# A change to a kernel

A Trainium2 kernel in raw Bass. Each change is traced through the code before it is run; then its result is given, and at the end why.

## The inputs

From the reference program:

~~~python
kernel_name = 'mk_dlrm_tower_d1_rec_r8_17b2c2'
~~~

The reference program's inputs, by name, type and shape:

~~~text
dense_ctx: float32 [2048, 16]
ids: int32 [2048, 32]
tbl_0: float32 [1000, 64]
tbl_1: float32 [125000, 64]
tbl_2: float32 [12500, 64]
tbl_3: float32 [1250, 64]
tbl_4: float32 [12500, 64]
tbl_5: float32 [125000, 64]
tbl_6: float32 [1000, 64]
tbl_7: float32 [12500, 64]
tbl_8: float32 [125000, 64]
tbl_9: float32 [1000, 64]
tbl_10: float32 [1000, 64]
tbl_11: float32 [1250, 64]
tbl_12: float32 [12500, 64]
tbl_13: float32 [12500, 64]
tbl_14: float32 [1250, 64]
tbl_15: float32 [1000, 64]
tbl_16: float32 [1250, 64]
tbl_17: float32 [12500, 64]
tbl_18: float32 [1250, 64]
tbl_19: float32 [12500, 64]
tbl_20: float32 [1000, 64]
tbl_21: float32 [1000, 64]
tbl_22: float32 [1000, 64]
tbl_23: float32 [12500, 64]
tbl_24: float32 [1250, 64]
tbl_25: float32 [1250, 64]
tbl_26: float32 [1250, 64]
tbl_27: float32 [1000, 64]
tbl_28: float32 [1250, 64]
tbl_29: float32 [1000, 64]
tbl_30: float32 [1000, 64]
tbl_31: float32 [1000, 64]
W_top1: float32 [512, 512]
b_top1: float32 [512]
W_top2: float32 [512, 256]
b_top2: float32 [256]
W_top3: float32 [256, 1]
L0_rec_kernel: float32 [64, 496, 64]
~~~

## The kernel

This version passes the check below.

~~~python
from contextlib import ExitStack
import concourse.bass as bass
from concourse import mybir
ALU = mybir.AluOpType
ACT = mybir.ActivationFunctionType
AX_X = mybir.AxisListType.X
F32 = mybir.dt.float32
I32 = mybir.dt.int32
U32 = mybir.dt.uint32
P = 128
BANK = 512
GF = 8
GS = GF // 2
T_RING = 3
SHARED_RING = 6
TURNED_RING = 8
BURST = 4
SUM_LAG = 5
LAST_SUM_LAG = 2
QUAD = 32
ORDER = ("first second",
         "turned0 cross0 turned0 cross0 first second",
         "turned0 cross1 turned0 turned1 cross0 turned1 turned0 turned1 first second",
         "turned0 cross1 turned2 turned0 cross1 turned2 cross0 turned1 turned2 turned0 cross1 turned2 first second")
PAUSE_AFTER = 4
EVAC_LEAD_0 = 2
EVAC_LEAD = 1
LAYER_LEAD = 1
DVE_SHARE = {"cross": 7, "first": 7, "second": 7}
LAST_SHARE = {30: 9, 31: 11}
K_LEAD = 3
TR_STEP = (-4, -2, 4, 15)
Z_STEP = 6
MLP_STEP = {("l1", 0): (1, 11), ("l1", 1): (1, 17), ("l1", 2): (1, 21), ("l1", 3): (2, 2),
            ("l2", 0): (2, 11), ("l2", 1): (2, 18), ("l3", 0): (2, 23)}
LAST_STEP = {("l1", 0): (1, 10), ("l1", 1): (1, 13), ("l1", 2): (1, 16), ("l1", 3): (1, 18),
             ("l2", 0): (1, 21), ("l2", 1): (1, 23), ("l3", 0): (1, 26)}
def plan(fields):
    slots = []
    for h in range(fields // GF):
        f = [GF * h + x for x in range(GF)]
        n = 0
        for word in ORDER[h].split():
            if word[:-1] in ("cross", "turned"):
                kind, g, a = word[:-1], int(word[-1]), n // h
                new, old = f[2 * a:2 * a + 2], [GF * g + x for x in range(GF)]
                n += 1
                if kind == "cross":
                    slots.append(((kind, g, h, a), [[(new[x], j) for j in old] for x in (0, 1)]))
                else:
                    slots.append(((kind, g, h, a), [[(i, j) for i in old[x::2] for j in new] for x in (0, 1)]))
            elif word == "first":
                slots.append(((word, h, h, GS - 1), [[(i, j) for i in (f[x], f[x + 2]) for j in f[4:8]] for x in (0, 1)]))
            else:
                slots.append(((word, h, h, GS - 1),
                              [[(f[i + 4 * k], f[j + 4 * k]) for k in (0, 1) for i, j in ((2, 1), (0, 2), (0, 3))],
                               [(f[i + 4 * k], f[j + 4 * k]) for k in (0, 1) for i, j in ((1, 0), (3, 1), (3, 2))]]))
    return slots
def bank_of(kind, x):
    return 1 - x if kind == "second" else x
def placed(kind, halves):
    return halves[1] + halves[0] if kind == "second" else halves[0] + halves[1]
def runs(pairs):
    out = []
    for m, (i, _) in enumerate(pairs):
        if out and out[-1][0] == i:
            out[-1][2] += 1
        else:
            out.append([i, m, 1])
    return out
def z_columns(slots):
    at, k, columns = 0, 0, []
    for (kind, *_), halves in slots:
        n = len(halves[0]) + len(halves[1])
        if kind == "turned":
            columns.append([2 * P + q % 2 * P + q // 2 * QUAD + 2 * k + j for q in range(n // 2) for j in (0, 1)])
            k += 1
        else:
            columns.append(list(range(at, at + n)))
            at += n
    return columns, list(range(at, 2 * P))
def dlrm_tower(nc, dense, ids, tables, W1, b1, W2, b2, W3, KT, out):
    B, DC = dense.shape
    NF = len(tables)
    D = tables[0].shape[1]
    H1, H2 = W2.shape
    TILES = B // P
    NP = NF * (NF - 1) // 2
    GROUPS = NF // GF
    KC = W1.shape[0] // P
    M1, M2 = H1 // P, H2 // P
    SLOTS = plan(NF)
    NS = len(SLOTS)
    SIZE = [len(halves[0]) + len(halves[1]) for _, halves in SLOTS]
    K_AT = [sum(SIZE[:s]) for s in range(NS)]
    UPRIGHT = [s for s in range(NS) if SLOTS[s][0][0] != "turned"]
    TURNED = [s for s in range(NS) if SLOTS[s][0][0] == "turned"]
    Z_COLUMNS, DENSE_AT = z_columns(SLOTS)
    ZB = KC - 2
    assert sum(SIZE) == NP and NP + DC == KC * P and KC == 4 and 2 * D == P and TILES % 2 == 0
    assert sorted(sum(Z_COLUMNS, DENSE_AT)) == list(range(KC * P))
    assert 2 * len(TURNED) == QUAD and len(TURNED) % BURST == 0 and len(UPRIGHT) % 2 == 0 and SHARED_RING % 2 == 0
    FIRST_BLOCK = 1 + max(n for n, s in enumerate(UPRIGHT) if Z_COLUMNS[s][0] < P)
    STEPS = TILES * NS
    first_right = [min(s for s, (k, _) in enumerate(SLOTS) if k[2] == g) for g in range(GROUPS)]
    first_own = [min(s for s, (k, _) in enumerate(SLOTS) if k[1] == k[2] == g) for g in range(GROUPS)]
    pairs = [{(min(x), max(x)) for half in halves for x in half} for _, halves in SLOTS]
    assert len(set().union(*pairs)) == NP
    last_right = [max(s for s, (k, _) in enumerate(SLOTS) if k[2] == g) for g in range(GROUPS)]
    MLPS = [(0,)] + [(2 * x - 1, 2 * x) for x in range(1, TILES // 2)] + [(TILES - 1,)]
    MLP_OF = {t: x for x, tiles in enumerate(MLPS) for t in tiles}
    REDUCES = [[tuple(UPRIGHT[n:n + 2]) for n in range(0, len(UPRIGHT), 2)] for t in range(TILES)]
    REDUCES[-1][-1:] = [(s,) for s in UPRIGHT[-2:]]
    def reduces_of(n):
        t, n = divmod(n, len(UPRIGHT))
        return sum(map(len, REDUCES[:t])) + sum(UPRIGHT.index(some[0]) < n for some in (REDUCES[t] if t < TILES else []))
    upright_at = {(t, s): len(UPRIGHT) * t + n for t in range(TILES) for n, s in enumerate(UPRIGHT)}
    turned_at = {(t, s): len(TURNED) * t + n for t in range(TILES) for n, s in enumerate(TURNED)}
    bursts = len(TURNED) // BURST
    burst_at = {NS * t + TURNED[BURST * n + BURST - 1] + (LAST_SUM_LAG if t == TILES - 1 else SUM_LAG): (t, n)
                for t in range(TILES) for n in range(bursts)}
    assert len(burst_at) == TILES * bursts
    evac_at = {NS * t + TURNED[-1] + SUM_LAG: t for t in range(TILES - 1)}
    STACKS = GROUPS * GS
    UNITS = [[range(0, GS), *(range(x, x + 1) for x in range(GS, STACKS))]]
    UNITS += [[range(GS * g, GS * g + GS) for g in range(GROUPS)]] * (TILES - 1)
    def unit_of(t, stack):
        return next(n for n, unit in enumerate(UNITS[t]) if stack in unit)
    turns = []
    for n, unit in enumerate(UNITS[0]):
        g, a = unit[0] // GS, unit[0] % GS
        turns.append((first_right[g] + g * a - 1, "tr", 0, n))
    for t in range(1, TILES):
        for g in range(GROUPS):
            turns.append((NS * t + TR_STEP[g], "tr", t, g))
    for t in range(TILES - 1):
        turns.append((NS * (t + 1) + Z_STEP, "z", t, 0))
    turns.sort(key=lambda x: x[0])
    turn_at = {use[1:]: n for n, use in enumerate(turns)}
    assert all(turn_at["z", t, 0] < turn_at["z", t + 1, 0] for t in range(TILES - 2))
    ring = []
    for at in range(-1, STEPS):
        if at >= 0:
            ring.append(at)
        ring += [-1 - n for n, use in enumerate(turns) if use[0] == at]
    place_in_ring = {x: n for n, x in enumerate(ring)}
    assert len(ring) == STEPS + len(turns) and ring[-3:] == [STEPS - 3, STEPS - 2, STEPS - 1]
    uses = []
    for x, tiles in enumerate(MLPS[:-1]):
        for (what, m), at in (LAST_STEP if tiles[-1] == TILES - 2 else MLP_STEP).items():
            uses.append((NS * (tiles[-1] + at[0]) + at[1], what, x, m))
    uses.sort(key=lambda x: x[0])
    ordinal = {use[1:]: n for n, use in enumerate(uses)}
    for x, tiles in enumerate(MLPS[:-1]):
        order = [ordinal["l1", x, m] for m in range(M1)] + [ordinal["l2", x, m] for m in range(M2)] + [ordinal["l3", x, 0]]
        assert order == sorted(order) and (x == 0 or ordinal["l2", x - 1, M2 - 1] < ordinal["l1", x, 0])
        assert uses[order[0]][0] > turns[turn_at["z", tiles[-1], 0]][0]
    turns_by, uses_by = {}, {}
    for n, (at, *use) in enumerate(turns):
        turns_by.setdefault(at, []).append((n, *use))
    for n, (at, *use) in enumerate(uses):
        uses_by.setdefault(at, []).append((n, *use))
    ctx = ExitStack()
    with ctx:
        def sb(name, shape, dt):
            return ctx.enter_context(nc.sbuf_tensor(name, shape, dt))
        def sem(name):
            return ctx.enter_context(nc.semaphore(name))
        kst = sb("kst", [P, NP * D // 2], F32)
        E = sb("E", [P, 2, NF, D], F32)
        eT = sb("eT", [P, 2, NF // 2, P], F32)
        prod = sb("prod", [P, SHARED_RING, 2 * BANK], F32)
        prod_t = sb("prod_t", [P, TURNED_RING, 2 * BANK], F32)
        z = sb("z", [P, 2, ZB * P], F32)
        zT = sb("zT", [P, 2, KC, 2 * P], F32)
        h1T = sb("h1T", [P, M1, 2 * P], F32)
        h2T = sb("h2T", [P, M2, 2 * P], F32)
        w1 = sb("w1", [P, KC, H1], F32)
        w2 = sb("w2", [P, M1, H2], F32)
        w3 = sb("w3", [P, M2], F32)
        b1c = sb("b1c", [P, M1], F32)
        b2c = sb("b2c", [P, M2], F32)
        ident = sb("ident", [P, P], F32)
        ones = sb("ones", [P, 2 * QUAD - 2], F32)
        idx = sb("idx", [P, TILES, NF], I32)
        y = sb("y", [1, 2, 2 * P], F32)
        pause = sb("pause", [P, BANK], F32)
        T = ctx.enter_context(nc.psum_tensor("T", [P, T_RING, 2 * BANK], F32))
        psE = ctx.enter_context(nc.psum_tensor("psE", [P, BANK], F32))
        psZ = ctx.enter_context(nc.psum_tensor("psZ", [P, BANK], F32))
        idx_first = sem("idx_first")
        idx_rest = sem("idx_rest")
        gathered_0 = [sem(f"gathered_0_{x}") for x in range(STACKS)]
        gathered = [[sem(f"gathered{u}_{g}") for g in range(GROUPS)] for u in range(2)]
        dense_in = [sem(f"dense_in{u}") for u in range(2)]
        weights_in = sem("weights_in")
        k_in = [sem(f"k_in{s}") for s in range(NS)]
        ident_0 = sem("ident_0")
        ident_1 = sem("ident_1")
        ones_0 = sem("ones_0")
        ones_1 = sem("ones_1")
        paused = sem("paused")
        turn_done = sem("turn_done")
        turn_out = sem("turn_out")
        layer_done = sem("layer_done")
        layer_out = sem("layer_out")
        t_ready = sem("t_ready")
        mult_done = sem("mult_done")
        dve_reduced = sem("dve_reduced")
        act_reduced = sem("act_reduced")
        summed = sem("summed")
        z_block_out = sem("z_block_out")
        tail_pe = sem("tail_pe")
        tail_act = sem("tail_act")
        tail_dve = sem("tail_dve")
        y_out = [sem(f"y_out{u}") for u in range(2)]
        def share(t, s):
            return LAST_SHARE.get(s, DVE_SHARE[SLOTS[s][0][0]]) if t == TILES - 1 else DVE_SHARE[SLOTS[s][0][0]]
        ends = [T[:, x % T_RING, BANK * y:BANK * y + P] for x in range(len(ring) - 3, len(ring)) for y in (0, 1)]
        Z_OUT, L1_OUT = (ends[0], ends[4]), (psE[:, 0:P], ends[1], ends[2], ends[3])
        L2_OUT, L3_OUT = (ends[5], psZ[:, 0:P]), ends[0]
        LAST_ZT = (len(MLPS) - 1) % 2
        def k_cols(s):
            return slice(K_AT[s] * D // 2, (K_AT[s] + SIZE[s]) * D // 2)
        def place(t, s):
            return prod[:, upright_at[t, s] % SHARED_RING, :]
        def place_turned(t, s):
            return prod_t[:, turned_at[t, s] % TURNED_RING, :]
        def s_ring(t, s):
            return place_in_ring[NS * t + s] % T_RING
        def halves_of(n, blocks):
            at = place_in_ring[-1 - n] % T_RING
            return T[:, at, :].rearrange("p (x c) -> p x c", x=2)[:, :, 0:blocks * D].rearrange("p x (k b) -> p k x b", b=D)
        block = ctx.enter_context(nc.Block())
        @block.sync
        def _(sp):
            def load_k(s):
                sp.dma_start(kst[:, k_cols(s)], KT[:, k_cols(s)]).then_inc(k_in[s], 16)
            def load_dense(t):
                to = z[:, t % 2, DENSE_AT[0]:DENSE_AT[0] + DC]
                sp.dma_start(to, dense[bass.ts(t, P), :]).then_inc(dense_in[t % 2], 16)
            def store_y(x):
                start, size = MLPS[x][0] * P, len(MLPS[x]) * P
                sp.dma_start(out[:, start:start + size], y[:, x % 2, 0:size]).then_inc(y_out[x % 2], 16)
            sp.dma_start(idx[:, 0, :], ids[0:P, :]).then_inc(idx_first, 16)
            for s in range(NS):
                stack = GS * SLOTS[s][0][2] + SLOTS[s][0][3] - K_LEAD
                if SLOTS[s][0][2] > 0 and (stack < 0 or SLOTS[s][0][2:] != SLOTS[s - 1][0][2:]):
                    sp.wait_ge(gathered_0[max(0, stack)], 16 * 2)
                load_k(s)
                if s == first_own[1]:
                    sp.dma_start(idx[:, 1:TILES, :], ids[P:B, :].rearrange("(t p) f -> p t f", p=P)).then_inc(idx_rest, 16)
            load_dense(0)
            load_dense(1)
            sp.wait_ge(gathered_0[STACKS - 1], 16 * 2)
            sp.dma_start(w1[:, :, :], W1.rearrange("(k p) m -> p k m", p=P)).then_inc(weights_in, 16)
            sp.dma_start(w2[:, :, :], W2.rearrange("(k p) m -> p k m", p=P)).then_inc(weights_in, 16)
            sp.dma_start(w3[:, :], W3).then_inc(weights_in, 16)
            sp.dma_start(b1c[:, :], b1).then_inc(weights_in, 16)
            sp.dma_start(b2c[:, :], b2).then_inc(weights_in, 16)
            for t in range(TILES):
                if t >= 1 and t + 1 < TILES:
                    sp.wait_ge(turn_done, turn_at["z", t - 1, 0] + 1)
                    load_dense(t + 1)
                for x, tiles in enumerate(MLPS[:-1]):
                    if NS * t <= uses[ordinal["l3", x, 0]][0] < NS * (t + 1):
                        sp.wait_ge(layer_out, ordinal["l3", x, 0] + 1)
                        store_y(x)
            sp.wait_ge(tail_act, 6)
            store_y(len(MLPS) - 1)
            for u in range(2):
                sp.wait_ge(y_out[u], 16 * len(MLPS[u::2]))
        @block.gpsimd
        def _(pool):
            def gather(t, f):
                u, g = t % 2, f // GF
                if t == 0 and f == 0:
                    pool.wait_ge(idx_first, 16)
                if t == 1 and f == 0:
                    pool.wait_ge(idx_rest, 16)
                if t >= 1 and NS * (t - 1) + f > 0:
                    pool.wait_ge(mult_done, NS * (t - 1) + f)
                nc.gpsimd.indirect_dma_start(
                    out=E[:, u, f, :], out_offset=None, in_=tables[f],
                    in_offset=bass.IndirectOffsetOnAxis(ap=idx[:, t, f:f + 1].bitcast(U32), axis=0),
                ).then_inc(gathered[u][g] if t else gathered_0[f // 2], 16)
            def keep_apart(n):
                if n > 0:
                    pool.wait_ge(paused, n)
                nc.gpsimd.memset(pause[:, :], 0.0).then_inc(paused, 1)
            nc.gpsimd.memset(ident[:, :], 0.0).then_inc(ident_0, 1)
            for f in range(GF):
                gather(0, f)
                if f % PAUSE_AFTER == PAUSE_AFTER - 1:
                    keep_apart(f // PAUSE_AFTER)
            pool.wait_ge(ident_0, 1)
            nc.gpsimd.affine_select(out=ident[:, :], in_=ident[:, :], compare_op=ALU.not_equal, fill=1.0,
                                    base=0, pattern=[[-1, P]], channel_multiplier=1).then_inc(ident_1, 1)
            for f in range(GF, NF):
                gather(0, f)
                if f % PAUSE_AFTER == PAUSE_AFTER - 1:
                    keep_apart(f // PAUSE_AFTER)
            for t in range(1, TILES):
                for f in range(NF):
                    gather(t, f)
        @block.scalar
        def _(act):
            def empty(n, what, t, m):
                act.wait_ge(turn_done, n + 1)
                if what == "tr":
                    unit = UNITS[t][m]
                    to = eT[:, t % 2, unit[0]:unit[-1] + 1, :]
                else:
                    at = MLPS[MLP_OF[t]].index(t) * P
                    to = zT[:, MLP_OF[t] % 2, 0:ZB, at:at + P]
                blocks = len(unit) if what == "tr" else ZB
                nc.scalar.activation(to.rearrange("p k (x b) -> p k x b", b=D), halves_of(n, blocks), ACT.Copy).then_inc(turn_out, 1)
            def evacuate(n, what, x, m):
                act.wait_ge(layer_done, n + 1)
                size = len(MLPS[x]) * P
                if what == "l1":
                    last = nc.scalar.activation(h1T[:, m, 0:size], psE[:, 0:size], ACT.Relu, bias=b1c[:, m:m + 1])
                elif what == "l2":
                    last = nc.scalar.activation(h2T[:, m, 0:size], psE[:, 0:size], ACT.Relu, bias=b2c[:, m:m + 1])
                else:
                    if x >= 2:
                        act.wait_ge(y_out[x % 2], 16 * (x // 2))
                    last = nc.scalar.activation(y[:, x % 2, 0:size], psE[0:1, 0:size], ACT.Copy)
                last.then_inc(layer_out, 1)
            def evacuate_block(t):
                at = MLPS[MLP_OF[t]].index(t) * P
                act.wait_ge(summed, bursts * (t + 1))
                nc.scalar.activation(zT[:, MLP_OF[t] % 2, ZB:KC, at:at + P], psZ[:, 0:2 * P].rearrange("p (k b) -> p k b", b=P), ACT.Copy).then_inc(z_block_out, 1)
            def reduce(t, s):
                act.wait_ge(mult_done, NS * t + s + 1)
                if s == UPRIGHT[0] and t >= 2:
                    act.wait_ge(turn_done, turn_at["z", t - 2, 0] + 1)
                for m in range(share(t, s), SIZE[s]):
                    x = place(t, s)[:, m * D:(m + 1) * D]
                    last = nc.scalar.activation(x, x, ACT.Copy, accum_out=z[:, t % 2, Z_COLUMNS[s][m]:Z_COLUMNS[s][m] + 1])
                last.then_inc(act_reduced, 1)
            empty_by, evacs_by = {}, {}
            for at, some in turns_by.items():
                empty_by.setdefault(max(-1, at - (EVAC_LEAD_0 if at < NS else EVAC_LEAD)), []).extend(some)
            for at, some in uses_by.items():
                evacs_by.setdefault(at - LAYER_LEAD, []).extend(some)
            first_layer = True
            for n, *use in empty_by.get(-1, []):
                empty(n, *use)
            for t in range(TILES):
                for s in range(NS):
                    if NS * t + s in evac_at:
                        evacuate_block(evac_at[NS * t + s])
                    for n, *use in empty_by.get(NS * t + s, []):
                        empty(n, *use)
                    for n, what, x, m in evacs_by.get(NS * t + s, []):
                        if what == "l1" and first_layer:
                            act.wait_ge(weights_in, 5 * 16)
                            first_layer = False
                        evacuate(n, what, x, m)
                    if (t, s) in upright_at:
                        reduce(t, s)
                    if (t, s) == (TILES - 1, NS - 3):
                        act.wait_ge(tail_pe, 1)
                        nc.scalar.activation(zT[:, LAST_ZT, 0, 0:P], Z_OUT[0], ACT.Copy).then_inc(tail_act, 1)
                        evacuate_block(TILES - 1)
            act.wait_ge(tail_pe, 2)
            nc.scalar.activation(zT[:, LAST_ZT, 1, 0:P], Z_OUT[1], ACT.Copy).then_inc(tail_act, 1)
            for m in (0, 2):
                act.wait_ge(tail_pe, 3 + m)
                nc.scalar.activation(h1T[:, m, 0:P], L1_OUT[m], ACT.Relu, bias=b1c[:, m:m + 1]).then_inc(tail_act, 1)
            act.wait_ge(tail_pe, 3 + M1)
            nc.scalar.activation(h2T[:, 0, 0:P], L2_OUT[0], ACT.Relu, bias=b2c[:, 0:1]).then_inc(tail_act, 1)
            act.wait_ge(tail_pe, 3 + M1 + M2)
            act.wait_ge(y_out[LAST_ZT], 16 * ((len(MLPS) - 1) // 2))
            nc.scalar.activation(y[:, LAST_ZT, 0:P], L3_OUT[0:1], ACT.Copy).then_inc(tail_act, 1)
        @block.vector
        def _(dve):
            def multiply(t, s):
                (kind, g, h, a), _ = SLOTS[s]
                u = t % 2
                dve.wait_ge(t_ready, NS * t + s + 1)
                if kind == "turned":
                    if t == 0 or s == first_right[h] or SLOTS[s - 1][0][0] != "turned":
                        dve.wait_ge(turn_out, turn_at["tr", t, unit_of(t, GS * h + a)] + 1)
                    n = turned_at[t, s] - TURNED_RING
                    if n >= 0:
                        dve.wait_ge(summed, n // BURST + 1)
                    j = (GF * h) // 2 + a
                    nc.vector.tensor_tensor(place_turned(t, s).rearrange("p (q b) -> p q b", b=P),
                                            T[:, s_ring(t, s), :].rearrange("p (q b) -> p q b", b=P),
                                            eT[:, u, j:j + 1, :].broadcast_to([P, 2 * GS, P]), ALU.mult).then_inc(mult_done, 1)
                    return
                if s == first_own[h]:
                    if t == 0:
                        for x in range(GS * h, GS * h + GS):
                            dve.wait_ge(gathered_0[x], 16 * 2)
                    else:
                        dve.wait_ge(gathered[u][h], 16 * GF * ((t + 1) // 2))
                before = upright_at[t, s] - SHARED_RING + 1
                if before > 0:
                    dve.wait_ge(act_reduced, before)
                    dve.wait_ge(dve_reduced, reduces_of(before))
                p = place(t, s)[:, 0:SIZE[s] * D].rearrange("p (x m h) -> p x m h", x=2, h=D)
                ts = T[:, s_ring(t, s), :].rearrange("p (x m h) -> p x m h", x=2, h=D)
                right = E[:, u, GF * g:GF * g + GF, :]
                if kind == "cross":
                    last = nc.vector.tensor_tensor(p, ts, right.unsqueeze(1).broadcast_to([P, 2, GF, D]), ALU.mult)
                elif kind == "first":
                    rights = right[:, 4:8, :].rearrange("p f h -> p (f h)").unsqueeze(1).broadcast_to([P, 4, 4 * D])
                    last = nc.vector.tensor_tensor(place(t, s).rearrange("p (k m) -> p k m", k=4),
                                                   T[:, s_ring(t, s), :].rearrange("p (k m) -> p k m", k=4), rights, ALU.mult)
                else:
                    rights = bass.AP(right.tensor, right.offset, [list(right.ap[0]), [D, 2], [4 * D, 2], [1, 3 * D]])
                    last = nc.vector.tensor_tensor(p.rearrange("p x (k m) h -> p x k (m h)", k=2),
                                                   ts[:, :, 0:6, :].rearrange("p x (k m) h -> p x k (m h)", k=2), rights, ALU.mult)
                last.then_inc(mult_done, 1)
            def reduce(t, some):
                k, at = share(t, some[0]), Z_COLUMNS[some[0]][0]
                by = Z_COLUMNS[some[-1]][0] - at if len(some) > 1 else P
                for n, s in enumerate(some):
                    assert share(t, s) == k and Z_COLUMNS[s][:k] == list(range(at + n * by, at + n * by + k))
                dve.wait_ge(mult_done, NS * t + some[-1] + 1)
                ring = upright_at[t, some[0]] % SHARED_RING
                p = prod[:, ring:ring + len(some), 0:k * D].rearrange("p x (n h) -> p x n h", h=D)
                to = z[:, t % 2, at:at + k]
                nc.vector.tensor_reduce(bass.AP(to.tensor, to.offset, [list(to.ap[0]), [by, len(some)], [1, k]]), p, AX_X, ALU.add).then_inc(dve_reduced, 1)
            nc.vector.memset(ones[:, :], 0.0).then_inc(ones_0, 1)
            dve.wait_ge(ones_0, 1)
            for x in (0, 1):
                nc.vector.memset(ones[x * D:x * D + D, QUAD - 2 + x:QUAD - 1 + x], 1.0).then_inc(ones_1, 1)
            for at in range(STEPS + 1):
                t, s = at // NS, at % NS
                if at < STEPS:
                    multiply(t, s)
                    if s == UPRIGHT[0] and t >= 2:
                        dve.wait_ge(turn_done, turn_at["z", t - 2, 0] + 1)
                t, s = (at - 1) // NS, (at - 1) % NS
                for some in REDUCES[t] if at >= 1 else []:
                    if some[-1] == s:
                        reduce(t, some)
            def relu(o, x, bias):
                nc.vector.tensor_scalar(o, x, bias, 0.0, ALU.add, ALU.max).then_inc(tail_dve, 1)
            for m in (1, 3):
                dve.wait_ge(tail_pe, 3 + m)
                relu(h1T[:, m, 0:P], L1_OUT[m], b1c[:, m:m + 1])
            dve.wait_ge(tail_pe, 4 + M1)
            relu(h2T[:, 1, 0:P], L2_OUT[1], b2c[:, 1:2])
        @block.tensor
        def _(pe):
            def free_place(at):
                if at >= T_RING:
                    x = ring[at - T_RING]
                    if x >= 0:
                        pe.wait_ge(mult_done, x + 1)
                    else:
                        pe.wait_ge(turn_out, -x)
            def transpose_rows(o, source):
                for x in (0, 1):
                    rows = slice(x * D, x * D + D)
                    last = nc.tensor.matmul(o[:, x, :], source[rows], ident[rows, rows], is_transpose=True, start=True, stop=True)
                return last
            def use_turn(n, what, t, m):
                at = place_in_ring[-1 - n]
                free_place(at)
                places = halves_of(n, GS)
                if what == "tr":
                    if t > 0:
                        pe.wait_ge(gathered[t % 2][m], 16 * GF * ((t + 1) // 2))
                    for k, x in enumerate(UNITS[t][m]):
                        if t == 0:
                            pe.wait_ge(gathered_0[x], 16 * 2)
                        last = transpose_rows(places[:, k, :, :], E[:, t % 2, 2 * x:2 * x + 2, :].rearrange("p f h -> p (f h)"))
                else:
                    pe.wait_ge(dve_reduced, reduces_of(len(UPRIGHT) * (t + 1)))
                    pe.wait_ge(act_reduced, len(UPRIGHT) * (t + 1))
                    pe.wait_ge(dense_in[t % 2], 16 * (t // 2 + 1))
                    for k in range(ZB):
                        last = transpose_rows(places[:, k, :, :], z[:, t % 2, k * P:(k + 1) * P])
                last.then_inc(turn_done, 1)
            def layer(o, w, src, blocks, part):
                for k in range(blocks)[part]:
                    last = nc.tensor.matmul(o, w(k), src[:, k, :], start=(k == 0), stop=(k == blocks - 1))
                return last
            def dense_layer(what, x, m, size, o, part=slice(None)):
                if what == "l1":
                    return layer(o, lambda k: w1[:, k, m * P:(m + 1) * P], zT[:, x % 2, :, 0:size], KC, part)
                if what == "l2":
                    return layer(o, lambda k: w2[:, k, m * P:(m + 1) * P], h1T[:, :, 0:size], M1, part)
                return layer(o[0:1], lambda k: w3[:, k:k + 1], h2T[:, :, 0:size], M2, part)
            def wait_inputs(what, x, m):
                if what == "l1" and m == 0:
                    if x == 0:
                        pe.wait_ge(weights_in, 5 * 16)
                    pe.wait_ge(z_block_out, MLPS[x][-1] + 1)
            def use_bank(n, what, x, m):
                if n > 0:
                    pe.wait_ge(layer_out, n)
                if what == "l1" and m == 0:
                    pe.wait_ge(turn_out, turn_at["z", MLPS[x][-1], 0] + 1)
                wait_inputs(what, x, m)
                size = len(MLPS[x]) * P
                dense_layer(what, x, m, size, psE[:, 0:size]).then_inc(layer_done, 1)
            def products(t, s):
                (kind, g, h, a), halves = SLOTS[s]
                if t == 0:
                    pe.wait_ge(k_in[s], 16)
                if t == 0 or s == first_right[h]:
                    pe.wait_ge(turn_out, turn_at["tr", t, unit_of(t, GS * h + a)] + 1)
                free_place(place_in_ring[NS * t + s])
                at = K_AT[s] * D // 2
                if kind == "turned":
                    for m in range(GS):
                        for x in (0, 1):
                            rows = slice(x * D, x * D + D)
                            last = nc.tensor.matmul(T[:, s_ring(t, s), x * BANK + m * P:x * BANK + (m + 1) * P],
                                                    kst[rows, at + m * P:at + (m + 1) * P], eT[rows, t % 2, GS * g + m, :],
                                                    start=True, stop=True)
                    last.then_inc(t_ready, 1)
                    return
                parts = [runs(half) for half in halves]
                order = [(x, *part) for both in zip(*parts) for x, part in enumerate(both)]
                order += [(x, *part) for x in (0, 1) for part in parts[x][min(map(len, parts)):]]
                for x, i, m, w in order:
                    rows = slice(x * D, x * D + D)
                    assert i % 2 == x
                    bank = bank_of(kind, x) * BANK
                    last = nc.tensor.matmul(T[:, s_ring(t, s), bank + m * D:bank + (m + w) * D],
                                            eT[rows, t % 2, i // 2, :], kst[rows, at + m * D:at + (m + w) * D], start=True, stop=True)
                last.then_inc(t_ready, 1)
            def sum_burst(t, n):
                pe.wait_ge(mult_done, NS * t + TURNED[BURST * n + BURST - 1] + 1)
                if n == 0 and t == 0:
                    pe.wait_ge(ones_1, 2)
                if n == 0 and t > 0:
                    pe.wait_ge(z_block_out, t)
                for k in range(BURST * n, BURST * n + BURST):
                    p = place_turned(t, TURNED[k])
                    for c in range(P // QUAD):
                        last = nc.tensor.matmul(psZ[c * QUAD:(c + 1) * QUAD, 0:2 * P], ones[:, QUAD - 2 - 2 * k:2 * QUAD - 2 - 2 * k],
                                                p[:, 2 * c * P:(2 * c + 2) * P], start=(k == 0), stop=(k == len(TURNED) - 1))
                last.then_inc(summed, 1)
            pe.wait_ge(ident_1, 1)
            for n, *use in turns_by.get(-1, []):
                use_turn(n, *use)
            for at in range(STEPS):
                products(at // NS, at % NS)
                for n, *use in turns_by.get(at, []):
                    use_turn(n, *use)
                for n, *use in uses_by.get(at, []):
                    use_bank(n, *use)
                if at in burst_at and at < STEPS - 1:
                    sum_burst(*burst_at[at])
            def transpose_last(k, slots):
                pe.wait_ge(dve_reduced, reduces_of(len(UPRIGHT) * (TILES - 1) + slots))
                pe.wait_ge(act_reduced, len(UPRIGHT) * (TILES - 1) + slots)
                nc.tensor.transpose(Z_OUT[k], z[:, (TILES - 1) % 2, k * P:(k + 1) * P], ident[:, :]).then_inc(tail_pe, 1)
            def last_l1(m, k):
                return nc.tensor.matmul(L1_OUT[m], w1[:, k, m * P:(m + 1) * P], zT[:, LAST_ZT, k, 0:P], start=(k == 2), stop=(k == 1))
            pe.wait_ge(mult_done, STEPS - 2)
            transpose_last(0, FIRST_BLOCK)
            for at in range(STEPS - 1, STEPS + LAST_SUM_LAG):
                if at in burst_at:
                    sum_burst(*burst_at[at])
            pe.wait_ge(layer_out, len(uses))
            pe.wait_ge(z_block_out, TILES)
            pe.wait_ge(dense_in[(TILES - 1) % 2], 16 * ((TILES - 1) // 2 + 1))
            for m in range(M1):
                if m == 2:
                    pe.wait_ge(mult_done, STEPS - 1)
                for k in (2, 3):
                    last_l1(m, k)
            pe.wait_ge(tail_act, 1)
            for m in range(M1):
                last_l1(m, 0)
            pe.wait_ge(mult_done, STEPS)
            transpose_last(1, len(UPRIGHT))
            pe.wait_ge(tail_act, 2)
            for m in range(M1):
                last_l1(m, 1).then_inc(tail_pe, 1)
            for k in range(M1):
                if k % 2:
                    pe.wait_ge(tail_dve, k // 2 + 1)
                else:
                    pe.wait_ge(tail_act, 3 + k // 2)
                for m in range(M2):
                    last = nc.tensor.matmul(L2_OUT[m], w2[:, k, m * P:(m + 1) * P], h1T[:, k, 0:P], start=(k == 0), stop=(k == M1 - 1))
                    if k == M1 - 1:
                        last.then_inc(tail_pe, 1)
            for k in range(M2):
                if k:
                    pe.wait_ge(tail_dve, 3)
                else:
                    pe.wait_ge(tail_act, 5)
                last = nc.tensor.matmul(L3_OUT[0:1], w3[:, k:k + 1], h2T[:, k, 0:P], start=(k == 0), stop=(k == M2 - 1))
            last.then_inc(tail_pe, 1)
def kernel(**inputs):
    import numpy as np
    import concourse.bacc as bacc
    from concourse.bass_utils import run_bass_kernel_spmd
    nc = bacc.Bacc("TRN2", target_bir_lowering=False, num_devices=1)
    arrays = {}
    def given(name, a):
        a = np.ascontiguousarray(a)
        arrays[name] = a
        return nc.dram_tensor(name, a.shape, mybir.dt.from_np(a.dtype), kind="ExternalInput").ap()
    fields = inputs["ids"].shape[1]
    args = [given(n, inputs[n]) for n in ("dense_ctx", "ids")]
    args.append([given(f"tbl_{f}", inputs[f"tbl_{f}"]) for f in range(fields)])
    def number(i, j):
        i, j = min(i, j), max(i, j)
        return i * (fields - 1) - i * (i - 1) // 2 + j - i - 1
    slots = plan(fields)
    W1 = np.asarray(inputs["W_top1"])
    pairs = W1.shape[0] - inputs["dense_ctx"].shape[1]
    columns, dense_at = z_columns(slots)
    W1z = np.empty_like(W1)
    for s, ((kind, *_), halves) in enumerate(slots):
        W1z[columns[s]] = W1[[number(i, j) for i, j in placed(kind, halves)]]
    W1z[dense_at] = W1[pairs:]
    args += [given("W_top1", W1z), given("b_top1", np.asarray(inputs["b_top1"]).reshape(-1, P).T),
             given("W_top2", inputs["W_top2"]), given("b_top2", np.asarray(inputs["b_top2"]).reshape(-1, P).T),
             given("W_top3", np.asarray(inputs["W_top3"]).reshape(-1, P).T)]
    k = np.asarray(inputs["L0_rec_kernel"])
    rows = [np.concatenate([k[:, number(i, j), :].T if i < j else k[:, number(i, j), :]
                            for _, halves in slots for i, j in halves[x]], axis=1) for x in (0, 1)]
    args.append(given("K_T", np.concatenate(rows, axis=0)))
    batch = inputs["ids"].shape[0]
    out = nc.dram_tensor("y_out_dram", (1, batch), F32, kind="ExternalOutput").ap()
    dlrm_tower(nc, *args, out)
    r = run_bass_kernel_spmd(nc, [arrays], core_ids=[0])
    return r.results[0]["y_out_dram"].reshape(batch, 1)
~~~

## The check

Each version is built for the chip and then run in the instruction-level simulator with its race detector on. The run must end, and the outputs must be finite and agree with the reference within bounds. A version can fail by a data race, a semaphore race, a deadlock, NaN or inf, wrong values, a read of memory that it has not written, or a refusal by the build. The simulator fills memory that was never written with NaN and refuses most reads of bytes that still belong to an earlier tile.

## Change 1, to the kernel above

~~~diff
--- before.py
+++ after.py
@@ -25,7 +25,6 @@
 PAUSE_AFTER = 4
 EVAC_LEAD_0 = 2
 EVAC_LEAD = 1
-LAYER_LEAD = 1
 DVE_SHARE = {"cross": 7, "first": 7, "second": 7}
 LAST_SHARE = {30: 9, 31: 11}
 K_LEAD = 3
@@ -135,9 +134,18 @@
             turns.append((NS * t + TR_STEP[g], "tr", t, g))
     for t in range(TILES - 1):
         turns.append((NS * (t + 1) + Z_STEP, "z", t, 0))
+    for x, tiles in enumerate(MLPS[:-1]):
+        for (what, m), at in (LAST_STEP if tiles[-1] == TILES - 2 else MLP_STEP).items():
+            turns.append((NS * (tiles[-1] + at[0]) + at[1], what, x, m))
     turns.sort(key=lambda x: x[0])
     turn_at = {use[1:]: n for n, use in enumerate(turns)}
-    assert all(turn_at["z", t, 0] < turn_at["z", t + 1, 0] for t in range(TILES - 2))
+    for x, tiles in enumerate(MLPS[:-1]):
+        order = [turn_at["z", t, 0] for t in tiles] + [turn_at["l1", x, m] for m in range(M1)]
+        order += [turn_at["l2", x, m] for m in range(M2)] + [turn_at["l3", x, 0]]
+        assert order == sorted(order) and (x == 0 or turn_at["l2", x - 1, M2 - 1] < turn_at["l1", x, 0])
+    turns_by = {}
+    for n, (at, *use) in enumerate(turns):
+        turns_by.setdefault(at, []).append((n, *use))
     ring = []
     for at in range(-1, STEPS):
         if at >= 0:
@@ -145,21 +153,6 @@
         ring += [-1 - n for n, use in enumerate(turns) if use[0] == at]
     place_in_ring = {x: n for n, x in enumerate(ring)}
     assert len(ring) == STEPS + len(turns) and ring[-3:] == [STEPS - 3, STEPS - 2, STEPS - 1]
-    uses = []
-    for x, tiles in enumerate(MLPS[:-1]):
-        for (what, m), at in (LAST_STEP if tiles[-1] == TILES - 2 else MLP_STEP).items():
-            uses.append((NS * (tiles[-1] + at[0]) + at[1], what, x, m))
-    uses.sort(key=lambda x: x[0])
-    ordinal = {use[1:]: n for n, use in enumerate(uses)}
-    for x, tiles in enumerate(MLPS[:-1]):
-        order = [ordinal["l1", x, m] for m in range(M1)] + [ordinal["l2", x, m] for m in range(M2)] + [ordinal["l3", x, 0]]
-        assert order == sorted(order) and (x == 0 or ordinal["l2", x - 1, M2 - 1] < ordinal["l1", x, 0])
-        assert uses[order[0]][0] > turns[turn_at["z", tiles[-1], 0]][0]
-    turns_by, uses_by = {}, {}
-    for n, (at, *use) in enumerate(turns):
-        turns_by.setdefault(at, []).append((n, *use))
-    for n, (at, *use) in enumerate(uses):
-        uses_by.setdefault(at, []).append((n, *use))
     ctx = ExitStack()
     with ctx:
         def sb(name, shape, dt):
@@ -186,8 +179,7 @@
         y = sb("y", [1, 2, 2 * P], F32)
         pause = sb("pause", [P, BANK], F32)
         T = ctx.enter_context(nc.psum_tensor("T", [P, T_RING, 2 * BANK], F32))
-        psE = ctx.enter_context(nc.psum_tensor("psE", [P, BANK], F32))
-        psZ = ctx.enter_context(nc.psum_tensor("psZ", [P, BANK], F32))
+        psZ = ctx.enter_context(nc.psum_tensor("psZ", [P, 2, BANK], F32))
         idx_first = sem("idx_first")
         idx_rest = sem("idx_rest")
         gathered_0 = [sem(f"gathered_0_{x}") for x in range(STACKS)]
@@ -202,8 +194,6 @@
         paused = sem("paused")
         turn_done = sem("turn_done")
         turn_out = sem("turn_out")
-        layer_done = sem("layer_done")
-        layer_out = sem("layer_out")
         t_ready = sem("t_ready")
         mult_done = sem("mult_done")
         dve_reduced = sem("dve_reduced")
@@ -217,8 +207,8 @@
         def share(t, s):
             return LAST_SHARE.get(s, DVE_SHARE[SLOTS[s][0][0]]) if t == TILES - 1 else DVE_SHARE[SLOTS[s][0][0]]
         ends = [T[:, x % T_RING, BANK * y:BANK * y + P] for x in range(len(ring) - 3, len(ring)) for y in (0, 1)]
-        Z_OUT, L1_OUT = (ends[0], ends[4]), (psE[:, 0:P], ends[1], ends[2], ends[3])
-        L2_OUT, L3_OUT = (ends[5], psZ[:, 0:P]), ends[0]
+        Z_OUT, L1_OUT = (ends[0], ends[4]), (psZ[:, TILES % 2, 0:P], ends[1], ends[2], ends[3])
+        L2_OUT, L3_OUT = (ends[5], psZ[:, (TILES - 1) % 2, 0:P]), ends[0]
         LAST_ZT = (len(MLPS) - 1) % 2
         def k_cols(s):
             return slice(K_AT[s] * D // 2, (K_AT[s] + SIZE[s]) * D // 2)
@@ -228,9 +218,8 @@
             return prod_t[:, turned_at[t, s] % TURNED_RING, :]
         def s_ring(t, s):
             return place_in_ring[NS * t + s] % T_RING
-        def halves_of(n, blocks):
-            at = place_in_ring[-1 - n] % T_RING
-            return T[:, at, :].rearrange("p (x c) -> p x c", x=2)[:, :, 0:blocks * D].rearrange("p x (k b) -> p k x b", b=D)
+        def two_banks(n):
+            return T[:, place_in_ring[-1 - n] % T_RING, :].rearrange("p (x c) -> p x c", x=2)
         block = ctx.enter_context(nc.Block())
         @block.sync
         def _(sp):
@@ -263,8 +252,8 @@
                     sp.wait_ge(turn_done, turn_at["z", t - 1, 0] + 1)
                     load_dense(t + 1)
                 for x, tiles in enumerate(MLPS[:-1]):
-                    if NS * t <= uses[ordinal["l3", x, 0]][0] < NS * (t + 1):
-                        sp.wait_ge(layer_out, ordinal["l3", x, 0] + 1)
+                    if NS * t <= turns[turn_at["l3", x, 0]][0] < NS * (t + 1):
+                        sp.wait_ge(turn_out, turn_at["l3", x, 0] + 1)
                         store_y(x)
             sp.wait_ge(tail_act, 6)
             store_y(len(MLPS) - 1)
@@ -307,30 +296,33 @@
         def _(act):
             def empty(n, what, t, m):
                 act.wait_ge(turn_done, n + 1)
-                if what == "tr":
-                    unit = UNITS[t][m]
-                    to = eT[:, t % 2, unit[0]:unit[-1] + 1, :]
+                if what in ("tr", "z"):
+                    if what == "tr":
+                        unit = UNITS[t][m]
+                        blocks, to = len(unit), eT[:, t % 2, unit[0]:unit[-1] + 1, :]
+                    else:
+                        at = MLPS[MLP_OF[t]].index(t) * P
+                        blocks, to = ZB, zT[:, MLP_OF[t] % 2, 0:ZB, at:at + P]
+                    last = nc.scalar.activation(to.rearrange("p k (x b) -> p x k b", b=D),
+                                                two_banks(n)[:, :, 0:blocks * D].rearrange("p x (k b) -> p x k b", b=D), ACT.Copy)
                 else:
-                    at = MLPS[MLP_OF[t]].index(t) * P
-                    to = zT[:, MLP_OF[t] % 2, 0:ZB, at:at + P]
-                blocks = len(unit) if what == "tr" else ZB
-                nc.scalar.activation(to.rearrange("p k (x b) -> p k x b", b=D), halves_of(n, blocks), ACT.Copy).then_inc(turn_out, 1)
-            def evacuate(n, what, x, m):
-                act.wait_ge(layer_done, n + 1)
-                size = len(MLPS[x]) * P
-                if what == "l1":
-                    last = nc.scalar.activation(h1T[:, m, 0:size], psE[:, 0:size], ACT.Relu, bias=b1c[:, m:m + 1])
-                elif what == "l2":
-                    last = nc.scalar.activation(h2T[:, m, 0:size], psE[:, 0:size], ACT.Relu, bias=b2c[:, m:m + 1])
-                else:
-                    if x >= 2:
-                        act.wait_ge(y_out[x % 2], 16 * (x // 2))
-                    last = nc.scalar.activation(y[:, x % 2, 0:size], psE[0:1, 0:size], ACT.Copy)
-                last.then_inc(layer_out, 1)
+                    x, size = t, len(MLPS[t]) * P
+                    source = two_banks(n)[:, :, 0:size // 2]
+                    def halves(o):
+                        return o.rearrange("p (x b) -> p x b", x=2)
+                    if what == "l1":
+                        last = nc.scalar.activation(halves(h1T[:, m, 0:size]), source, ACT.Relu, bias=b1c[:, m:m + 1])
+                    elif what == "l2":
+                        last = nc.scalar.activation(halves(h2T[:, m, 0:size]), source, ACT.Relu, bias=b2c[:, m:m + 1])
+                    else:
+                        if x >= 2:
+                            act.wait_ge(y_out[x % 2], 16 * (x // 2))
+                        last = nc.scalar.activation(halves(y[:, x % 2, 0:size]), source[0:1], ACT.Copy)
+                last.then_inc(turn_out, 1)
             def evacuate_block(t):
                 at = MLPS[MLP_OF[t]].index(t) * P
                 act.wait_ge(summed, bursts * (t + 1))
-                nc.scalar.activation(zT[:, MLP_OF[t] % 2, ZB:KC, at:at + P], psZ[:, 0:2 * P].rearrange("p (k b) -> p k b", b=P), ACT.Copy).then_inc(z_block_out, 1)
+                nc.scalar.activation(zT[:, MLP_OF[t] % 2, ZB:KC, at:at + P], psZ[:, t % 2, 0:2 * P].rearrange("p (k b) -> p k b", b=P), ACT.Copy).then_inc(z_block_out, 1)
             def reduce(t, s):
                 act.wait_ge(mult_done, NS * t + s + 1)
                 if s == UPRIGHT[0] and t >= 2:
@@ -339,11 +331,9 @@
                     x = place(t, s)[:, m * D:(m + 1) * D]
                     last = nc.scalar.activation(x, x, ACT.Copy, accum_out=z[:, t % 2, Z_COLUMNS[s][m]:Z_COLUMNS[s][m] + 1])
                 last.then_inc(act_reduced, 1)
-            empty_by, evacs_by = {}, {}
+            empty_by = {}
             for at, some in turns_by.items():
                 empty_by.setdefault(max(-1, at - (EVAC_LEAD_0 if at < NS else EVAC_LEAD)), []).extend(some)
-            for at, some in uses_by.items():
-                evacs_by.setdefault(at - LAYER_LEAD, []).extend(some)
             first_layer = True
             for n, *use in empty_by.get(-1, []):
                 empty(n, *use)
@@ -351,13 +341,11 @@
                 for s in range(NS):
                     if NS * t + s in evac_at:
                         evacuate_block(evac_at[NS * t + s])
-                    for n, *use in empty_by.get(NS * t + s, []):
-                        empty(n, *use)
-                    for n, what, x, m in evacs_by.get(NS * t + s, []):
+                    for n, what, x, m in empty_by.get(NS * t + s, []):
                         if what == "l1" and first_layer:
                             act.wait_ge(weights_in, 5 * 16)
                             first_layer = False
-                        evacuate(n, what, x, m)
+                        empty(n, what, x, m)
                     if (t, s) in upright_at:
                         reduce(t, s)
                     if (t, s) == (TILES - 1, NS - 3):
@@ -463,44 +451,46 @@
             def use_turn(n, what, t, m):
                 at = place_in_ring[-1 - n]
                 free_place(at)
-                places = halves_of(n, GS)
+                banks = two_banks(n)
                 if what == "tr":
                     if t > 0:
                         pe.wait_ge(gathered[t % 2][m], 16 * GF * ((t + 1) // 2))
                     for k, x in enumerate(UNITS[t][m]):
                         if t == 0:
                             pe.wait_ge(gathered_0[x], 16 * 2)
-                        last = transpose_rows(places[:, k, :, :], E[:, t % 2, 2 * x:2 * x + 2, :].rearrange("p f h -> p (f h)"))
-                else:
+                        last = transpose_rows(banks[:, :, k * D:(k + 1) * D], E[:, t % 2, 2 * x:2 * x + 2, :].rearrange("p f h -> p (f h)"))
+                elif what == "z":
                     pe.wait_ge(dve_reduced, reduces_of(len(UPRIGHT) * (t + 1)))
                     pe.wait_ge(act_reduced, len(UPRIGHT) * (t + 1))
                     pe.wait_ge(dense_in[t % 2], 16 * (t // 2 + 1))
                     for k in range(ZB):
-                        last = transpose_rows(places[:, k, :, :], z[:, t % 2, k * P:(k + 1) * P])
+                        last = transpose_rows(banks[:, :, k * D:(k + 1) * D], z[:, t % 2, k * P:(k + 1) * P])
+                else:
+                    wait_inputs(what, t, m)
+                    last = dense_layer(what, t, m, len(MLPS[t]) * P // 2, banks)
                 last.then_inc(turn_done, 1)
-            def layer(o, w, src, blocks, part):
-                for k in range(blocks)[part]:
-                    last = nc.tensor.matmul(o, w(k), src[:, k, :], start=(k == 0), stop=(k == blocks - 1))
+            def layer(banks, half, w, source, blocks):
+                for order in (((0, 0), (1, 1)), ((1, 0), (0, 1))):
+                    for k in range(blocks):
+                        for x, to in order:
+                            rows = slice(x * D, x * D + D)
+                            last = nc.tensor.matmul(banks[:, to, 0:half], w(k)[rows], source(k)[rows, to * half:(to + 1) * half],
+                                                    start=(x == to and k == 0), stop=(x != to and k == blocks - 1))
                 return last
-            def dense_layer(what, x, m, size, o, part=slice(None)):
+            def dense_layer(what, x, m, half, banks):
                 if what == "l1":
-                    return layer(o, lambda k: w1[:, k, m * P:(m + 1) * P], zT[:, x % 2, :, 0:size], KC, part)
+                    return layer(banks, half, lambda k: w1[:, k, m * P:(m + 1) * P], lambda k: zT[:, x % 2, k, :], KC)
                 if what == "l2":
-                    return layer(o, lambda k: w2[:, k, m * P:(m + 1) * P], h1T[:, :, 0:size], M1, part)
-                return layer(o[0:1], lambda k: w3[:, k:k + 1], h2T[:, :, 0:size], M2, part)
+                    return layer(banks, half, lambda k: w2[:, k, m * P:(m + 1) * P], lambda k: h1T[:, k, :], M1)
+                return layer(banks[0:1], half, lambda k: w3[:, k:k + 1], lambda k: h2T[:, k, :], M2)
             def wait_inputs(what, x, m):
                 if what == "l1" and m == 0:
                     if x == 0:
                         pe.wait_ge(weights_in, 5 * 16)
                     pe.wait_ge(z_block_out, MLPS[x][-1] + 1)
-            def use_bank(n, what, x, m):
-                if n > 0:
-                    pe.wait_ge(layer_out, n)
-                if what == "l1" and m == 0:
                     pe.wait_ge(turn_out, turn_at["z", MLPS[x][-1], 0] + 1)
-                wait_inputs(what, x, m)
-                size = len(MLPS[x]) * P
-                dense_layer(what, x, m, size, psE[:, 0:size]).then_inc(layer_done, 1)
+                elif m == 0:
+                    pe.wait_ge(turn_out, turn_at[("l1", x, M1 - 1) if what == "l2" else ("l2", x, M2 - 1)] + 1)
             def products(t, s):
                 (kind, g, h, a), halves = SLOTS[s]
                 if t == 0:
@@ -532,12 +522,12 @@
                 pe.wait_ge(mult_done, NS * t + TURNED[BURST * n + BURST - 1] + 1)
                 if n == 0 and t == 0:
                     pe.wait_ge(ones_1, 2)
-                if n == 0 and t > 0:
-                    pe.wait_ge(z_block_out, t)
+                if n == 0 and t > 1:
+                    pe.wait_ge(z_block_out, t - 1)
                 for k in range(BURST * n, BURST * n + BURST):
                     p = place_turned(t, TURNED[k])
                     for c in range(P // QUAD):
-                        last = nc.tensor.matmul(psZ[c * QUAD:(c + 1) * QUAD, 0:2 * P], ones[:, QUAD - 2 - 2 * k:2 * QUAD - 2 - 2 * k],
+                        last = nc.tensor.matmul(psZ[c * QUAD:(c + 1) * QUAD, t % 2, 0:2 * P], ones[:, QUAD - 2 - 2 * k:2 * QUAD - 2 - 2 * k],
                                                 p[:, 2 * c * P:(2 * c + 2) * P], start=(k == 0), stop=(k == len(TURNED) - 1))
                 last.then_inc(summed, 1)
             pe.wait_ge(ident_1, 1)
@@ -547,8 +537,6 @@
                 products(at // NS, at % NS)
                 for n, *use in turns_by.get(at, []):
                     use_turn(n, *use)
-                for n, *use in uses_by.get(at, []):
-                    use_bank(n, *use)
                 if at in burst_at and at < STEPS - 1:
                     sum_burst(*burst_at[at])
             def transpose_last(k, slots):
@@ -562,7 +550,7 @@
             for at in range(STEPS - 1, STEPS + LAST_SUM_LAG):
                 if at in burst_at:
                     sum_burst(*burst_at[at])
-            pe.wait_ge(layer_out, len(uses))
+            pe.wait_ge(turn_out, len(turns))
             pe.wait_ge(z_block_out, TILES)
             pe.wait_ge(dense_in[(TILES - 1) % 2], 16 * ((TILES - 1) // 2 + 1))
             for m in range(M1):
~~~

### Trace

1. The diff, in order.
- `LAYER_LEAD` goes; layer steps join `turns`; `uses`, `ordinal` and `uses_by` go; the order assert is rebuilt on `turn_at`.
- PSUM: `psE` is removed and `psZ` becomes `[P, 2, BANK]`. `layer_done` and `layer_out` are removed.
- `L1_OUT[0]` is now `psZ[:, TILES % 2, 0:P]`, and `L2_OUT[1]` is `psZ[:, (TILES - 1) % 2, 0:P]`.
- `halves_of` becomes `two_banks`. SP waits on `turn_out` for `l3`.
- ACT: `empty` takes the layers too; `evacuate_block` reads `psZ[:, t % 2]`.
- PE: `layer` splits rows and columns into halves over two banks; `wait_inputs` gains `turn_out` waits; `sum_burst` waits for `t - 1`; the tail waits for `turn_out >= len(turns)`.

2. Space and names. PSUM is T, 3×2 = 6 banks, plus `psZ`, 2 banks: 8, as before. No printed line still uses `psE`, `halves_of`, `uses`, `layer_out` or the `part` argument.

3. Do the asserts hold? ORDER gives 2+6+10+14 = 32 slots. TURNED = 2,4,8,10,11,13,14,15,18,20,21,23,25,26,27,29. Modulo 32, layer turns fall at 11, 17, 21, 2, 11, 18, 23, or 10, 13, 16, 18, 21, 23, 26 for the last listed pair. From tile 1 on, `tr` falls at 28, 30, 4, 15 and `z` at 6. Two uses at 11 belong to pairs in alternate tiles, so none share a step. For x, `z` is at 32(T+1)+6 and `l1` 0 at 32(T+1)+11 or +10. `l2` of x-1 ends at 32T+18, earlier. The last layer turn is at step 26 of the final tile, so `ring[-3:]` stays the three last slots.

4. Does `turn_out` count in turn order? ACT places turn `at` at position at-2 in tile 0 and at-1 later, in increasing order. PE issues turns in the same order. Thus `turn_out >= n+1` means turns 0..n are emptied.

5. Ring reuse. Final tile around step 15: ring is 15, tr, 16, l1(16), 17, 18, l1(18), 19. `l1(16)` frees slot 15 by `mult_done`; 17 frees `tr` by `turn_out`; `l1(18)` frees `l1(16)` by `turn_out`. ACT empties `l1(16)` at position 15. Around step 34: 34, l1, 35, 36, tr; `tr` reuses the place of `l1` after `turn_out`. Each bank rewrite therefore has a wait on its reader.

6. Can ACT and PE block each other? ACT at position 17 waits for the turn of step 18 before its reduce 17. PE at 18 needs products three places back, whose multiplies need `act_reduced` of an upright five or more earlier, and in the final tile also turns that ACT empties at positions 14 and 15, all already done. `l2` at 21 needs `l1` 3 emptied, ACT position 17. `l3` at 26 needs `l2` 1 emptied, position 22. In the usual schedule `l2` at 43 needs position 33, and `l3` at 55 needs position 49. `l1` 0 at 43 needs `z_block_out`, given at ACT position 34, which needs the burst PE issues after step 34, before 43. No cycle appears.

7. Do the arithmetic halves give the full product? With k = 0..3 for `l1`, the first pass is rows 0-63 into bank 0 and rows 64-127 into bank 1; the second is rows 64-127 into bank 0 and rows 0-63 into bank 1. Column range is `to * half` each time. For x = 0, size 128, half 64; otherwise half 128. `start=(x == to and k == 0)` fires once per bank, on the first write; `stop` once, on the last. Every row half of every k reaches each bank. Both groups are open together, but in different banks, so one `first_mm` does not clear the other's bits. ACT reads `[:, :, 0:size // 2]` and writes `(x b)` with x = 2, restoring column order. `l3` uses `banks[0:1]`, one weight column, one output row: consistent.

8. Two row tiles into one bank? The Trainium skill's PSUM page says different row tiles must not write one bank at the same time, and software must keep them apart. Within the first pass, tile 0 has bank 0 and tile 1 has bank 1; within the second they are swapped. At the turnover the sequence is (0,0), (1,1), (1,0), (0,1). The (1,0) uses the same rows as (1,1), so it follows that stream; (0,0) started before (1,1) with the same length, and the TensorE page says matmuls start and complete in program order. (0,1) starts after (1,0) has started, hence after (1,1) has streamed. The reversed order in the second tuple is what separates them. Had it been (0,1) first, it could have met (1,1) in bank 1. A little risk remains in how drain is modelled.

9. Removed `layer_out` waits. Before, each layer waited for all earlier evacuations. Now `l2` 0 waits for `turn_at["l1", x, M1 - 1]` and `l3` for `l2` M2-1. Since `turn_out` is ordered, all four h1T blocks are written. `l2` 1 comes after the same wait on PE. Overwriting h1T in x+1: ACT waits for `turn_done` of `l1`, later than PE's `l2` of x; completion in order covers it. h2T and zT go the same way. `l1` 0 keeps `z_block_out` and gains `turn_out` of `z` inside `wait_inputs`.

10. `psZ` double bank. Tile t writes bank t % 2, first used by tile t-2. `z_block_out >= t - 1` means tiles 0..t-2 are evacuated: t = 2 waits for 1, tile 0. Tiles 0 and 1 find fresh banks. While ACT reads bank 0 PE may write bank 1, no collision. `start=(k == 0)` still opens each bank and quadrant.

11. Tail. TILES is even: `L1_OUT[0]` is bank 0, last holding tile TILES-2, evacuated; the final block is in bank 1, read before `z_block_out >= TILES`. `L2_OUT[1]` reuses bank 1 after that wait. `turn_out >= len(turns)` is met by ACT position 25, ahead of its `tail_pe` wait at NS-3 = 29. It also orders DVE's h1T and h2T writes after ACT's.

12. Transposes and copies. `banks[:, :, k * D:(k + 1) * D]` gives the same bytes as the former place k, and both ACT operands are now `p x k b`, so shapes match with three free dimensions. SP's y store waits for `turn_out` of `l3`; ACT's reuse of y waits for `y_out`. Both are closed.

13. Weighing. No fault was found. The riskiest new access is the change of row tile on one bank in `layer`; `((1, 0), (0, 1))` together with in-order matmuls closes it. The forecast is a pass.

Verdict before the run: it passes the check (chance of passing: 85 in 100).

### Result

The version failed with a data race.

~~~text
PsumBankConflict: PSUM bank conflict (core 0): PE WRITE(T) and the earlier PE WRITE(T) both use PSUM bank 2, partitions 0-31, and nothing orders them: the earlier instruction is PE instruction #393 and engine PE is only synchronized with PE instructions through #370. PSUM collision: two Tensor Engine matmuls from different row tiles (stationary operands at SBUF partitions 0 and 64, tiling mode 64x128) write the same PSUM bank quadrant (partitions 0-127 and 0-127) without ordering. The PE array runs different row tiles of one tiling mode concurrently; on trn2 this is NRT error 1004 (PSUM_COLLISION) at 4 or more fp32 columns per matmul and silently wrong sums at 1-2 columns.
Prior Instruction I-7696 :  PE Matmult out=[dt.float32@T_set+1024:[[3072, 128], [1, 64]]] in=[dt.float32@zT_set+768:[[2048, 64], [1, 64]], dt.float32@w1_set+1536:[[2048, 64], [1, 128]]] start_tensor_calc=False stop_tensor_calc=False tile_size=(64, 128) tile_position=(0, 0) 
Current Instruction I-7698 :  PE Matmult out=[dt.float32@T_set+1024:[[3072, 128], [1, 64]]] in=[dt.float32@zT_set+131072:[[2048, 64], [1, 64]], dt.float32@w1_set+131072:[[2048, 64], [1, 128]]] start_tensor_calc=False stop_tensor_calc=False tile_size=(64, 128) tile_position=(64, 0) 
~~~

## Trying a fix

Step 8 considered this hand-over but trusted program order. Instructions I-7696 (`zT_set+768`, k = 3, rows 0-63) and I-7698 (`zT_set+131072`, k = 0, rows 64-127) both write `T_set+1024`; only a wait or an explicit drain orders these different row tiles, and `layer` has none between passes.

~~~diff
--- before.py
+++ after.py
@@ -195,4 +195,5 @@
         turn_done = sem("turn_done")
         turn_out = sem("turn_out")
+        pass_done = sem("pass_done")
         t_ready = sem("t_ready")
         mult_done = sem("mult_done")
@@ -470,6 +471,10 @@
                     last = dense_layer(what, t, m, len(MLPS[t]) * P // 2, banks)
                 last.then_inc(turn_done, 1)
+            passes = iter(range(1, len(turns) + 1))
             def layer(banks, half, w, source, blocks):
                 for order in (((0, 0), (1, 1)), ((1, 0), (0, 1))):
+                    if order[0][0] == 1:
+                        last.then_inc(pass_done, 1)
+                        pe.wait_ge(pass_done, next(passes))
                     for k in range(blocks):
                         for x, to in order:
~~~

The last matmul of pass one raises `pass_done`, and PE waits for it before either bank changes row tile; in-order completion covers the earlier matmul into bank 0 too. All three layer kinds share the code. Each layer adds one increment, and the next follows the previous wait, so counts match and no deadlock arises. One semaphore is added where two were removed. The remaining risk is a second fault in the ring or tail that the first hid. Chance of passing: 90 in 100.

The patched version passed the check.

The pass confirms that one awaited completion per layer, between the two passes, satisfies the check, and no second fault appeared; the patched version was not run on a chip. The patch cures the fault: `pass_done` orders both row tiles in both banks. It gives up any overlap of the second pass with the end of the first. Full 128-row matmuls on the column halves would need no such wait.

## Why change 1 failed

The deciding rule is in the message and on the PSUM page of the Trainium skill: different row tiles must not write one bank at the same time, and software must synchronize them. Before the change these layers used full 128-row matmuls into `psE`, so there was no second row tile.

Row tiles of one tiling mode that write the same PSUM bank quadrant at the same time give error 1004 on a chip at this width. Whether this interleaved order really overlaps there was not run, so harm is unclear.

The trace in hindsight. Step 8 went wrong. It reached the exact place and quoted the PSUM rule, then closed it with "(1,0) uses the same rows as (1,1), so it follows that stream". That is a timing argument from issue order and equal lengths, taken as synchronization. In-order completion does not show that two streams or their drains into one bank never overlap. Step 13 rested its pass on this. The patched version keeps the order of the matmuls and adds the missing wait.

Step 6 also mixed step bases. For the first MLP, `l1` 0 is at 43, but `MLP_STEP` puts `l1` 3 at 66, `l2` at 75 and 82, and `l3` at 87. Its "`l2` at 43" and "`l3` at 55" are counted from step 32, and step 5's `l1` at 34 likewise. The wait order it drew from them is unchanged.

To carry over. When a full-array matmul is split into row tiles that later swap PSUM banks, look for a completion wait between the last write of one row tile and the first write of the other in each bank. Issue order with a matmul in between does not provide it for this check.
